# A change to a kernel

A Trainium2 kernel in raw Bass. Each change is traced through the code before it is run; then its result is given, and at the end why.

## The inputs

The reference program's inputs, by name, type and shape:

~~~text
x: float32 [64, 64, 256]
ctx_2048: float32 [64, 64, 256]
mask_Bx1xSxS2_ff0: float32 [64, 1, 64, 64]
mask_BxS2_ik0: int32 [64, 64]
L0_xattn_Wn: float32 [64, 64]
L0_xattn_bn: float32 [64]
L0_xattn_Wm: float32 [64, 64]
L0_xattn_bm: float32 [64]
L0_xattn_Wl: float32 [64, 64]
L0_xattn_bl: float32 [64]
L0_xattn_Wo: float32 [64, 64]
L0_xattn_bo: float32 [64]
L1_xattn_Wq: float32 [256, 256]
L1_xattn_bq: float32 [256]
L1_xattn_Wk: float32 [256, 64]
L1_xattn_bk: float32 [64]
L1_xattn_Wv: float32 [256, 64]
L1_xattn_bv: float32 [64]
L1_xattn_Wo: float32 [256, 256]
L1_xattn_bo: float32 [256]
L1_xattn_gamma: float32 [256]
L1_xattn_beta: float32 [256]
L2_xattn_q_w: float32 [256, 256]
L2_xattn_q_b: float32 [256]
L2_xattn_kv_w: float32 [256, 512]
L2_xattn_kv_b: float32 [512]
L2_xattn_out_w: float32 [256, 256]
L2_xattn_out_b: float32 [256]
L2_xattn_postnorm_w: float32 [256]
L2_xattn_mlp_w1: float32 [256, 1024]
L2_xattn_mlp_b1: float32 [1024]
L2_xattn_mlp_w2: float32 [1024, 256]
L2_xattn_mlp_b2: float32 [256]
L3_xattn_ln1_w: float32 [256]
L3_xattn_ln1_b: float32 [256]
L3_xattn_ln2_w: float32 [256]
L3_xattn_ln2_b: float32 [256]
L3_xattn_maa_x: float32 [256]
L3_xattn_maa_w1: float32 [256, 160]
L3_xattn_maa_w2: float32 [5, 32, 256]
L3_xattn_maa_stack: float32 [1, 5, 256]
L3_xattn_time_decay: float32 [256]
L3_xattn_td_w1: float32 [256, 64]
L3_xattn_td_w2: float32 [64, 256]
L3_xattn_u: float32 [32, 8, 1]
L3_xattn_Wr: float32 [256, 256]
L3_xattn_Wk: float32 [256, 256]
L3_xattn_Wv: float32 [256, 256]
L3_xattn_Wg: float32 [256, 256]
L3_xattn_Wo: float32 [256, 256]
L3_xattn_gn_w: float32 [256]
L3_xattn_gn_b: float32 [256]
L3_xattn_ffn_maa_k: float32 [256]
L3_xattn_ffn_maa_r: float32 [256]
L3_xattn_Wfk: float32 [256, 256]
L3_xattn_Wfr: float32 [256, 256]
L3_xattn_Wfv: float32 [256, 256]
~~~

## The kernel

This version passes the check below. Parts that the changes do not touch are left out, as marked.

~~~python
from contextlib import ExitStack
import concourse.bass as bass
from concourse import mybir
from concourse.alu_op_type import AluOpType as ALU
F32 = mybir.dt.float32
I32 = mybir.dt.int32
ACT = mybir.ActivationFunctionType
X = mybir.AxisListType.X
B, L, E = 64, 64, 256
NB = 8
NP = NB // 2
GROUPS = B // NB
TOK = NB * L
KT = E // 128
KVH, GQ, HD1 = 8, 4, 8
HD2, KEYS = 16, 2 * L
HPT = 128 // HD2
HID = 4 * E
HS = 8
NMIX, DM, DD = 5, 32, 64
LP = L + 1
SOFT = 6
MASKED = -1.0e30
def _vector_rows():
    rows, at = {}, 0
# ... lines 26 to 29 left out
        rows[name] = (at, n)
        at += n
    return rows, at
def build(nc, a, out):
    with ExitStack() as ctx:
        def sb(name, shape, dt=F32):
            return ctx.enter_context(nc.sbuf_tensor(name, shape, dt))
        sems = {}
        def sig(name):
            if name not in sems:
                sems[name] = ctx.enter_context(nc.semaphore(name))
            return sems[name]
        banks = [ctx.enter_context(nc.psum_tensor(f"bank{i}", [128, 512], F32)) for i in range(8)]
# ... lines 43 to 48 left out
        def fill(pe, ring, tile):
# ... lines 50 to 52 left out
            if n:
                pe.wait_ge(sig(f"bank{b}_free"), n)
            fills[b] = n + 1
            place[tile] = (b, n + 1)
            return banks[b], sig(f"bank{b}_full")
        def take(eng, tile):
            b, n = place[tile]
            eng.wait_ge(sig(f"bank{b}_full"), n)
            return banks[b], sig(f"bank{b}_free")
        def linker(eng, name):
            count = [0]
            def link(ins):
                count[0] += 1
                ins.then_inc(sig(name), 1)
                eng.wait_ge(sig(name), count[0])
# ... lines 68 to 71 left out
        pick = sb("pick", [128, HS, 128])
        kvmask = sb("kvmask", [128, KVH])
# ... lines 74 to 76 left out
        ones2 = sb("ones2", [128, 48])
        ones32 = sb("ones32", [128, 48])
        eps5 = sb("eps5", [128, 1])
        eps6 = sb("eps6", [128, 1])
# ... lines 81 to 86 left out
        wk1 = sb("wk1", [128, KT, KVH * HD1])
        wv1 = sb("wv1", [128, KT, KVH * HD1])
        wo1 = sb("wo1", [128, 2, E])
        wq2 = sb("wq2", [128, KT, E])
        wkv2 = sb("wkv2", [128, KT, 2 * E])
        wo2 = sb("wo2", [128, KT, E])
# ... lines 93 to 99 stand in the diff
        wt = {w: sb(f"t_{w}", [128, KT, E]) for w in SQUARE}
        row1 = sb("row1", [128, E])
        row2 = sb("row2", [128, E])
        row_b2 = sb("row_b2", [128, E])
        row_gamma = sb("row_gamma", [128, E])
# ... lines 105 to 111 stand in the diff
        mv = sb("mv", [128, 2 * NP, 2])
        rstd = sb("rstd", [128, 2 * NP])
        xh = c0
        xr = sb("xr", [128, NP, E])
        early = sb("early", [128, 11264])
        soft_ring = sb("soft_ring", [128, SOFT, 512])
        qring = sb("qring", [128, 2, KT, HPT // 2, L])
        seg_max = sb("seg_max", [128, SOFT, 8])
        vbd = sb("vbd", [128, NB, 4, 48])
# ... lines 121 to 123 left out
        late = sb("late", [128, 10856])
        x3 = sb("x3", [128, NP, E])
        edge = sb("edge", [128, 2, KT, NB])
# ... lines 127 to 145 left out
        soft = soft_ring[:, :, :]
# ... lines 147 to 154 left out
        pT1 = cut(early, 0, 2, 4, 2, GQ, L)
        pT2 = cut(early, 0, 4, 2, KT, 2, 128)
        attended = cut(early, 6144, 2, 2, 2 * L)
        over = cut(early, 6656, 2, 256)
        kT1 = cut(early, 0, NP, L)
        kbd = cut(early, 4096, NP, KVH, L)
        x1T = cut(early, 8192, 2, KT, 2, 2, L)
        q1 = cut(early, 9216, NP, GQ, L)
        k2T = cut(early, 4096, KT, NB, KEYS)
        q2T = cut(early, 7168, KT, NB, L)
        v2 = cut(early, 8192, NB, E // 32, 48)
        v2_flat = v2[:, :, :, :].rearrange("p b h n -> p (b h) n")
        v2_heads = v2_flat.rearrange("p h (s d) -> p h s d", d=HD2)[:, :, 0:3:2, :]
# ... lines 168 to 179 left out
        xf = cut(late, 9280, 2, TOK)
# ... lines 181 to 190 left out
        xcP = cut(late, 0, KT, NB, LP)
# ... lines 192 to 200 left out
        mask1_in = a["mask_Bx1xSxS2_ff0"].rearrange("(n b) o l s -> n (o l) b s", b=NB)
        mask2_in = a["mask_BxS2_ik0"].rearrange("(n b) s -> n b s", b=NB)
        s0_in = a["ctx_2048"].rearrange("b c t -> b (c t)")[:, 2 * E:2 * E + HS * E].rearrange(
            "(n b) (k p j) -> n k p b j", b=NB, k=KT, j=HS)
        LOG_EXP, TANH, GELU = "natural_log_exp_and_others", "exp_and_others", "gelu_apprx_tanh_and_others"
        def load_ahead(act, after, wait_for_context, wait_for_input):
            wait_for_context()
            act.dma_start(c0[:, :, :], c_in[after]).then_inc(sig("c0_in"), 16)
            for rows in (slice(0, 64), slice(64, 128)):
                act.dma_start(mask1[rows, :, :], mask1_in[after]).then_inc(sig("mask1_in"), 16)
            wait_for_input()
            act.dma_start(x0[:, :, :], x_in[after]).then_inc(sig("x0_in"), 16)
        def deviations_ahead(act, link):
            act.wait_ge(sig("stats0_ready"), 1)
            link(nc.scalar.activation(rstd[:, :], mv[:, :, 1], ACT.Ln, bias=eps5[:, :]))
            nc.scalar.activation(rstd[:, :], rstd[:, :], ACT.Exp, scale=-0.5).then_inc(sig("rstd0_ready"), 1)
        def normalize_ahead(dve, link):
# ... lines 218 to 229 left out
            for n in range(2 * NP):
                dst, src = (ch, c0) if n < NP else (xh0, x0)
                nc.vector.tensor_scalar(dst[:, n % NP, :], src[:, n % NP, :], mv[:, n, 0:1], rstd[:, n:n + 1],
                                        ALU.subtract, ALU.mult).then_inc(sig("ahead_ready"), 1)
        new_block()
        with nc.Block() as block:
            @block.gpsimd
            def _(pool):
                link = linker(pool, "pool_step")
# ... lines 239 to 252 stand in the diff
                    up = [[step, shape[0]]] + ([[0, shape[1]]] if len(shape) > 1 else [])
                    link(nc.gpsimd.memset(t, 1.0))
                    link(nc.gpsimd.affine_select(out=t, in_=t, compare_op=ALU.is_ge, fill=0.0, base=0,
                                                 pattern=pattern, channel_multiplier=1))
# ... lines 257 to 259 left out
                band(hmask[:, :], (HPT,), HD2, HD2)
# ... lines 261 to 277 left out
            def _(sp):
                sp.wait_ge(sig("zeroed"), 1)
                for w in conv:
                    for h in range(2):
                        sp.dma_start(conv[w][64 * h:64 * h + 64, 64 * h:64 * h + 64], a[f"L0_xattn_{w}"]).then_inc(sig("conv_in"), 16)
                for row, name in (("bn", "L0_xattn_bn"), ("bm", "L0_xattn_bm"), ("bl", "L0_xattn_bl"),
                                  ("bo", "L0_xattn_bo"), ("bk", "L1_xattn_bk")):
                    r = ROWS[row][0]
                    sp.dma_start(vrows[r:r + 1, :].rearrange("o (h c) -> o h c", h=2),
                                 a[name].rearrange("(o n c) -> o n c", o=1, n=1).broadcast_to([1, 2, 64])).then_inc(sig("rows_in"), 16)
                r = ROWS["bq"][0]
                for h in range(2):
                    sp.dma_start(vrows[r:r + GQ, 64 * h:64 * h + 64].rearrange("g (k d) -> g k d", d=HD1),
                                 a["L1_xattn_bq"].rearrange("(k g d) -> g k d", g=GQ, d=HD1)).then_inc(sig("rows_in"), 16)
                r = ROWS["bv"][0]
                for s in range(2):
                    sp.dma_start(vrows[r:r + 1, :].rearrange("o (j e) -> o j e", e=32)[:, :, 16 * s:16 * s + 16],
                                 a["L1_xattn_bv"].rearrange("(o j e) -> o j e", o=1, e=16)).then_inc(sig("rows_in"), 16)
                with nc.allow_non_contiguous_dma(reason="interleaved biases"):
                    for row, s in (("k_b", 0), ("v_b", 1)):
                        r, n = ROWS[row]
                        sp.dma_start(vrows[r:r + n, :].unsqueeze(2),
                                     a["L2_xattn_kv_b"].rearrange("(n p s) -> s n p", p=128, s=2)[s].unsqueeze(2)).then_inc(sig("rows_in"), 16)
                sp.wait_ge(sig("rows_in"), 16 * (5 + 2 + 2 + 2))
                sp.sem_inc(sig("rows_all"), 1)
                for t, name in ((row1, "L1_xattn_bo"), (row2, "L2_xattn_out_b"), (row_b2, "L2_xattn_mlp_b2"),
                                (row_gamma, "L1_xattn_gamma"), (cut(late, 1536, E), "L1_xattn_beta")):
                    sp.dma_start(t[:, :], a[name].rearrange("(o n) -> o n", o=1).broadcast_to([128, E])).then_inc(sig("spread_in"), 16)
                sp.wait_ge(sig("spread_in"), 80)
                sp.sem_inc(sig("spread_all"), 1)
            @block.scalar
            def _(act):
# ... lines 310 to 315 left out
                act.dma_start(wo2[:, :, :], a["L2_xattn_out_w"].rearrange("(k p) n -> p k n", p=128)).then_inc(sig("plain_in"), 16)
                for t, name in ((cut(late, 512, KT, E), "L1_xattn_Wq"), (wk1, "L1_xattn_Wk"), (wv1, "L1_xattn_Wv"), (wq2, "L2_xattn_q_w"),
                                (wkv2, "L2_xattn_kv_w"), (w1, "L2_xattn_mlp_w1"), (w2, "L2_xattn_mlp_w2"),
                                (maa1, "L3_xattn_maa_w1"), (td1, "L3_xattn_td_w1")):
                    act.dma_start(t[:, :, :], a[name].rearrange("(k p) n -> p k n", p=128)).then_inc(sig("plain_in"), 16)
                for j in range(4):
                    for s in range(2):
                        for k in range(2):
# ... lines 324 to 333 stand in the diff
                act.wait_ge(sig("plain_in"), 16 * (1 + 9 + 16 + 5 + 1))
                act.sem_inc(sig("plain_all"), 1)
            @block.tensor
            def _(pe):
                pe.wait_ge(sig("bands"), 1)
# ... lines 339 to 367 left out
            def _(dve):
# ... lines 369 to 371 left out
                nc.vector.tensor_tensor(kvmask[:, :], block8[:, 0:8, 0], block8[:, 8:16, 0], ALU.add)
                nc.vector.tensor_tensor(hmask4[:, :], hmask[:, 0:HPT // 2], hmask[:, HPT // 2:HPT], ALU.add)
                nc.vector.tensor_copy(ones2[:, 16:32], half[:, :, :].rearrange("p a b -> p (a b)"))
                link(nc.vector.scalar_tensor_tensor(out=center8[:, :], in0=flat8, scalar=-1.0 / HS, in1=ident[:, :], op0=ALU.mult, op1=ALU.add))
                for j in range(HS):
                    nc.vector.tensor_copy(pick[:, j, :].rearrange("p (h j) -> p h j", j=HS)[:, :, j], block8[:, :, j])
                normalize_ahead(dve, link)
                t, free = take(dve, "vec")
                link(nc.vector.tensor_copy(vec[:, :], t[:, 0:128]))
                dve.sem_inc(free, 1)
                for w in ("gn_w", "gn_b"):
                    r = ROWS[w][0]
                    nc.vector.tensor_scalar(vec[:, r:r + 2], vec[:, r:r + 2], 0.5, None, ALU.mult)
                bias = cut(late, 1024, 3, 128)
                for n, col in enumerate((v("bv"), v("v_b", 0), v("v_b", 1))):
                    ins = nc.vector.tensor_copy(bias[:, n, :], col.broadcast_to([128, 128]))
                ins.then_inc(sig("bias_spread"), 1)
                t, free = take(dve, "conv")
# ... lines 390 to 396 left out
                for k in range(KT):
                    nc.vector.tensor_copy(wq1[:, k, :, :].rearrange("p g (h d) -> p h g d", d=HD1),
                                          cut(late, 512, KT, KVH, GQ, HD1)[:, k])
                dve.wait_ge(sig("spread_all"), 1)
                t, free = take(dve, "row1")
                nc.vector.tensor_tensor(row1[:, :], t[:, 0:E], row1[:, :], ALU.add).then_inc(free, 1)
                t, free = take(dve, "row2")
                link(nc.vector.tensor_tensor(row2[:, :], t[:, 0:E], row2[:, :], ALU.add))
                dve.sem_inc(free, 1)
                for t in (row2, row_b2):
                    nc.vector.tensor_tensor(t[:, :], t[:, :], cut(late, 1536, E), ALU.add)
        def clear_all():
            nums = sorted(s.num for s in sems.values())
            with nc.Block() as between:
                @between.gpsimd
                def _(pool):
# ... lines 413 to 425 left out
        for stage in STAGES:
# ... lines 427 to 429 left out
        UNITS = 4 * NP
        A1 = U0 + 6
        A2 = A1 + UNITS + 5
        END = A2 + UNITS + 10
        def unit(i):
            if A1 <= i < A1 + UNITS:
                return i - A1
            return i - A2 + UNITS if A2 <= i < A2 + UNITS else -1
        def pair_of(i):
            return unit(i) // 4 if unit(i) >= 0 and unit(i) % 4 == 0 else -1
        def group_block(now, before, after):
# ... lines 441 to 448 left out
                    while count[0] <= max(due):
                        step()
                return step, rest
            with nc.Block() as block:
# ... lines 453 to 459 stand in the diff
                        for n in range(KT * HS):
                            k, j = n // HS, n % HS
                            sp.wait_ge(sig("vP_ready"), k + 1)
                            if n < 3:
                                sp.wait_ge(sig("tanh_g"), KT)
                            else:
                                sp.wait_ge(sig("kv_done"), n - 2)
                            sp.dma_start(vj[:, n % 3, :], vP[j::HS, k, :, :].rearrange("h b t -> h (b t)").unsqueeze(1).broadcast_to(
                                [16, HS, PT])).then_inc(sig(f"vj{n % 3}_in"), 16)
                        sp.wait_ge(sig("out_ready"), NP)
                        sp.dma_start(out_v[before], thn[:, :, :]).then_inc(sig("stored"), 16)
                        sp.wait_ge(sig("stored"), 16)
                @block.tensor
                def _(pe):
                    mm, tr = nc.tensor.matmul, nc.tensor.transpose
                    def product(tile, cols, terms, ring="turn"):
                        t, full = fill(pe, ring, tile)
                        for n, (lhsT, rhs) in enumerate(terms):
                            ins = mm(t[0:lhsT_cols(lhsT), 0:cols], lhsT, rhs, start=n == 0, stop=n == len(terms) - 1)
                        ins.then_inc(full, 1)
# ... lines 480 to 485 left out
                    def natural(tile, q, lhsT, rhs, ring="turn"):
                        t, full = fill(pe, ring, (tile, q))
                        for p in range(2):
                            for k, r in enumerate(rhs):
                                ins = mm(t[:, E * p:E * p + E], lhsT(2 * q + p, k), r, start=k == 0, stop=k == len(rhs) - 1)
# ... lines 491 to 498 stand in the diff
                        def mixed(n, w):
                            pe.wait_ge(sig("xm_ready"), KT * (n + 1))
                            square(w, lambda k: xm[:, (n + 1) % 2, k, :])
                        def project(w, moving):
# ... lines 503 to 506 left out
                            flip(stage, xh3, "late")
                        elif stage == "maa":
                            pe.wait_ge(sig("x1m_ready"), KT)
                            product("maaA", 512, [(maa1[:, k, 0:128], xm[:, 0, k, :]) for k in range(KT)], "late")
# ... lines 511 to 517 stand in the diff
                            product("td", 512, [(td1[:, k, :], xm[:, 1, k, :]) for k in range(KT)], "late")
# ... lines 519 to 525 stand in the diff
                            mixed(2, "Wv")
                        elif stage == "r":
                            mixed(3, "Wr")
                        elif stage == "g":
                            mixed(4, "Wg")
                        elif stage == "bonus":
                            for k in range(KT):
                                pe.wait_ge(sig("ruk_ready"), k + 1)
                                product((stage, k), 512, [(block8[:, :, :], ruk[:, k, :])], "late")
                        elif stage[0] == "scan":
                            n = stage[1] - 3
                            if 0 <= n < KT * HS:
# ... lines 538 to 540 left out
                                else:
                                    b, c = place["o3", k]
                                    t, full = banks[b], sig(f"bank{b}_full")
                                pe.wait_ge(sig("rs_ready"), n + 1)
                                mm(t[:, :], pick[:, j, :], rs[:, j % 2, :], start=j == 0, stop=j == HS - 1).then_inc(
                                    full if j == HS - 1 else sig("rs_used"), 1)
                        elif stage == "center":
                            for k in range(KT):
                                pe.wait_ge(sig("o3_ready"), k + 1)
                                product((stage, k), 512, [(center8[:, :], ruk[:, k, :])], "late")
                        elif stage == "variance":
                            for k in range(KT):
                                pe.wait_ge(sig("sq_ready"), k + 1)
                                product((stage, k), 512, [(block8[:, :, :], sq[:, k, :])], "late")
# ... lines 555 to 570 left out
                    if now is None:
# ... lines 572 to 574 left out
                    for q in range(2):
                        product(("mm", q), 512, [(conv["Wm"][:, :], ch[:, 2 * q:2 * q + 2, :])])
                    for q in range(2):
                        product(("mn", q), 512, [(conv["Wn"][:, :], xh0[:, 2 * q:2 * q + 2, :])])
# ... lines 579 to 776 left out
                def _(act):
                    link = linker(act, "act_step")
                    af = nc.scalar.activation
# ... lines 780 to 784 left out
                    def rsqrt(dst, src, eps, scale, name):
                        tables(LOG_EXP)
                        link(af(dst, src, ACT.Ln, bias=eps[:, :], scale=scale))
                        af(dst, dst, ACT.Exp, scale=-0.5).then_inc(sig(name), 1)
# ... lines 789 to 795 left out
                    def layer3(stage):
# ... lines 797 to 801 left out
                        elif stage == "turn":
                            for k in range(KT):
                                drain((stage, k), xaP[:, k, :, 1:LP], lambda t: batches(t[:, :]), ACT.Identity, "xaP_ready",
                                      bias=v("ln1_b", k), scale=v("ln1_w", k))
                        elif stage == "maa":
                            tables(TANH, GELU)
                            drain("maaA", xf[:, 0, :], whole, ACT.Tanh, "xf_ready")
                            drain("maaB", xf[0:DM, 1, :], lambda t: t[0:DM, :], ACT.Tanh, "xf_ready")
                        elif stage == "k":
                            for k in range(KT):
                                drain((stage, k), kP[:, k, :, 1:LP], lambda t: batches(t[:, :]), ACT.Identity, "kP_ready")
                        elif stage == "td":
                            tables(TANH, GELU)
                            drain("td", xf[64:64 + DD, 1, :], lambda t: t[0:DD, :], ACT.Tanh, "td_ready")
                        elif stage == "decay":
# ... lines 817 to 819 left out
                            for k in range(KT):
                                af(wP[:, k, :, 1:LP], wP[:, k, :, 1:LP], ACT.Exp, scale=-1.0).then_inc(sig("wP_ready"), 1)
                        elif stage == "v":
                            for k in range(KT):
                                drain((stage, k), vP[:, k, :, 1:LP], lambda t: batches(t[:, :]), ACT.Identity, "vP_ready")
                        elif stage == "r":
                            for k in range(KT):
                                drain((stage, k), rT[:, k, :], whole, ACT.Identity, "rT_ready")
# ... lines 828 to 835 left out
                        elif stage == "center":
                            for k in range(KT):
                                t, free = take(act, (stage, k))
                                af(ogT[:, k, :], t[:, :], ACT.Identity).then_inc(sig("oc_ready"), 1)
                                link(af(sq[:, k, :], t[:, :], ACT.Square))
                                act.sem_inc(free, 1)
                                act.sem_inc(sig("sq_ready"), 1)
                        elif stage == "variance":
                            tables(LOG_EXP)
                            for k in range(KT):
                                drain((stage, k), rgn[:, k, :], whole, ACT.Ln, "var_read", bias=eps5[:, :], scale=1.0 / HS)
                            for k in range(KT):
                                af(rgn[:, k, :], rgn[:, k, :], ACT.Exp, scale=-0.5).then_inc(sig("rgn_ready"), 1)
# ... lines 849 to 851 left out
                        elif stage == "turn 2":
                            for k in range(KT):
                                drain((stage, k), xcP[:, k, :, 1:LP], lambda t: batches(t[:, :]), ACT.Identity, "xcP_ready",
                                      bias=v("ln2_b", k), scale=v("ln2_w", k))
                        elif stage == "ffn k":
                            for k in range(KT):
                                drain((stage, k), kkT[:, k, :], whole, ACT.Relu, "fk_read")
                            for k in range(KT):
                                af(kkT[:, k, :], kkT[:, k, :], ACT.Square).then_inc(sig("kk_ready"), 1)
                        elif stage == "ffn r":
                            tables(TANH, GELU)
                            for q in range(2):
                                drain((stage, q), thn[:, 2 * q:2 * q + 2, :], lambda t: t[:, :].rearrange("p (n e) -> p n e", n=2),
                                      ACT.Tanh, "thn_ready", scale=0.5)
                    step, rest = beside(layer3)
                    tables(LOG_EXP)
                    if now is None:
                        rest()
                        return
                    for q in range(2):
                        t, free = take(act, ("mm", q))
                        link(af(mm0[:, 2 * q:2 * q + 2, :].rearrange("p n t -> p (n t)"), t[:, :], ACT.Identity, bias=v("bm")))
# ... lines 874 to 878 left out
                    for k in range(KT):
                        drain(("cT", k), hT[:, k, :, 0, :], lambda t: batches(t[:, :]), ACT.Identity, "cT_ready")
                    step()
                    def exps0(u):
                        tables(LOG_EXP, TANH)
                        t, free = take(act, ("s0", u))
                        act.wait_ge(sig("nmax0_ready"), u + 1)
                        if u >= SOFT:
                            act.wait_ge(sig("pT0_ready"), u - SOFT + 1)
                        for b in range(2):
                            ins = af(soft[:, u % SOFT, 256 * b:256 * b + 256], t[:, 256 * b:256 * b + 256], ACT.Exp,
                                     bias=nmax0[:, u, b:b + 1], accum_out=den0[:, u, b:b + 1])
                        link(ins)
                        act.sem_inc(free, 1)
                        act.sem_inc(sig("exp0"), 1)
                    def exps(u):
# ... lines 895 to 900 stand in the diff
                            g = 2 * (u // 2 % 2)
                            ins = af(pT1[:, (u // 4) % 2, :, u % 2, g:g + 2, :], t[:, :].rearrange("p (j g l) -> p j g l", j=4, g=2), ACT.Identity)
                        else:
                            ins = af(pT2[:, (u // 2) % 4, u % 2].rearrange("p h j l -> p (h j l)"), t[:, :], ACT.Identity)
                        ins.then_inc(sig("pT_ready"), 1)
                        act.wait_ge(sig("pT_ready"), u + 1)
                        act.sem_inc(free, 1)
                    def totals(c):
                        tables(LOG_EXP)
                        t, _ = take(act, ("attended", c))
                        if c >= 2:
                            act.wait_ge(sig("at_ready"), c - 1)
                        link(af(over[:, c % 2, :], t[:, 0:256], ACT.Ln))
                        af(over[:, c % 2, :], over[:, c % 2, :], ACT.Exp, scale=-1.0).then_inc(sig("over_ready"), 1)
                    def between(i):
                        for h in range(2):
                            r = slice(2 * h, 2 * h + 2)
                            if i == 4 * h + 11:
                                drain(("x1T", h), x1T[:, h].rearrange("p k n b l -> p (k n b l)"), lambda t: t[:, :], ACT.Identity, "x1T_ready")
                            if i == A1 + 8 * h + 15:
                                act.wait_ge(sig("stats1_ready"), h + 1)
                                rsqrt(rstd[:, r], mv[:, r, 1], eps6, 1.0, "rstd1_ready")
                            if i == A1 + 8 * h + 17:
                                t, free = take(act, ("lT", h))
                                for k in range(KT):
                                    ins = af(hT[:, k, 4 * h:4 * h + 4, 1, :], batches(t[:, 256 * k:256 * k + 256]), ACT.Identity,
                                             bias=v("beta", k), scale=v("gamma", k)).then_inc(sig("lT_ready"), 1)
                                act.wait_ge(sig("lT_ready"), KT * (h + 1))
                                act.sem_inc(free, 1)
                            if i == A1 + 8 * h + 19:
                                for k in range(KT):
                                    drain(("k2", k, h), k2T[:, k, 4 * h:4 * h + 4, :], lambda t: t[:, :].rearrange("p (b n) -> p b n", n=KEYS),
                                          ACT.Identity, "k2_ready", bias=v("k_b", k))
                            if i == A2 + 8 * h + 15:
                                for p in (2 * h, 2 * h + 1):
                                    act.wait_ge(sig("x_added"), NP + p + 1)
                                    link(af(xh[:, p, :], xr[:, p, :], ACT.Square, accum_out=stats[:, p, 0:1]))
                                rsqrt(rstd[:, r], stats[:, r, 0], eps6, 1.0 / E, "rstd2_ready")
                            if i == A2 + 8 * h + 17:
                                t, free = take(act, ("xnT", h))
                                for k in range(KT):
                                    af(xnT[:, h, k, :], t[:, 256 * k:256 * k + 256], ACT.Identity, scale=v("post", k)).then_inc(sig("xnT_ready"), 1)
                                act.wait_ge(sig("xnT_ready"), KT * (h + 1))
                                act.sem_inc(free, 1)
                    for i in range(END):
# ... lines 946 to 951 stand in the diff
                            act.wait_ge(sig("rden0_ready"), i)
                            s = soft[:, (i - 1) % SOFT, 256:512]
                            af(s, s, ACT.Identity, scale=rden0[:, i - 1, 1:2]).then_inc(sig("p0b_ready"), 1)
                        between(i)
                        if pair_of(i - 8) >= 0:
                            totals(pair_of(i - 8))
                        if unit(i) >= 0:
                            exps(unit(i))
# ... lines 960 to 974 left out
                def _(dve):
                    link = linker(dve, "dve_step")
                    tt, ts, stt = nc.vector.tensor_tensor, nc.vector.tensor_scalar, nc.vector.scalar_tensor_tensor
                    def filled(tile):
                        b, n = place[tile]
                        dve.wait_ge(sig(f"bank{b}_full"), n)
                    def batches(ap):
                        return ap.rearrange("p (b l) -> p b l", l=L)
# ... lines 983 to 992 left out
                    def normalize(dst, src, m, r, name):
                        for p in range(NP):
                            ts(dst[:, p, :], src[:, p, :], m[:, p, 0:1], r[:, p:p + 1], ALU.subtract, ALU.mult).then_inc(sig(name), 1)
                    def layer3(stage):
                        def mix(n, f):
                            if n:
                                filled({1: "maaB", 2: "td", 3: ("k", 1), 4: ("v", 1)}[n])
                            for k in range(KT):
                                t, free = take(dve, (stage, k))
                                m = xm[:, (n + 1) % 2, k, :]
                                link(stt(out=m, in0=t[:, :], scalar=v("maa", 2 * f + k), in1=sx[:, k, :], op0=ALU.add, op1=ALU.mult))
                                dve.sem_inc(free, 1)
                                tt(batches(m), batches(m), xaP[:, k, :, 1:LP], ALU.add).then_inc(sig("xm_ready"), 1)
                        def scan(n):
# ... lines 1007 to 1010 left out
                            nc.vector.tensor_tensor_scan(sj[:, n % 2, :], wP[:, k, :, :].rearrange("p b t -> p (b t)"), aj[:, n % 2, :], 0.0,
                                                         ALU.mult, ALU.add).then_inc(sig("sj_ready"), 1)
                        def read(n):
# ... lines 1014 to 1021 left out
                            tt(batches(rs[:, n % 2, :]), batches(rT[:, k, :]),
                               sj[:, n % 2, :].rearrange("p (b t) -> p b t", t=LP)[:, :, 0:L], ALU.mult).then_inc(sig("rs_ready"), 1)
# ... lines 1024 to 1033 left out
                        elif stage == "shift":
                            dve.wait_ge(sig("edge3_ready"), 1)
                            for k in range(KT):
# ... lines 1037 to 1039 left out
                                stt(out=batches(xm[:, 0, k, :]), in0=s, scalar=v("maa_x", k), in1=xaP[:, k, :, 1:LP],
                                    op0=ALU.mult, op1=ALU.add).then_inc(sig("x1m_ready"), 1)
# ... lines 1042 to 1044 left out
                        elif stage == "r u k":
# ... lines 1046 to 1049 left out
                            for k in range(KT):
                                link(stt(out=gg[:, k, :], in0=gg[:, k, :], scalar=1.0, in1=ruk[:, k, :], op0=ALU.add, op1=ALU.mult))
                                stt(out=batches(ruk[:, k, :]), in0=batches(rT[:, k, :]), scalar=v("u", k),
                                    in1=kP[:, k, :, 1:LP], op0=ALU.mult, op1=ALU.mult).then_inc(sig("ruk_ready"), 1)
# ... lines 1054 to 1067 left out
                        elif stage == "gate":
                            for k in range(KT):
# ... lines 1070 to 1073 left out
                                tt(ogT[:, k, :], ogT[:, k, :], gg[:, k, :], ALU.mult).then_inc(sig("ogT_ready"), 1)
# ... lines 1075 to 1084 left out
                        elif stage == "shift 2":
                            dve.wait_ge(sig("edge4_ready"), 1)
                            for k in range(KT):
# ... lines 1088 to 1090 left out
                                for dst, name in ((xk2, "k"), (xr2, "r")):
                                    stt(out=batches(dst[:, k, :]), in0=s, scalar=v(f"ffn_{name}", k), in1=xcP[:, k, :, 1:LP],
                                        op0=ALU.mult, op1=ALU.add).then_inc(sig(f"x{name}2_ready"), 1)
                        elif stage == "ffn v":
                            for q in range(2):
                                t, free = take(dve, (stage, q))
                                dve.wait_ge(sig("thn_ready"), q + 1)
                                th = flat(thn[:, 2 * q:2 * q + 2, :])
                                link(stt(out=th, in0=th, scalar=1.0, in1=t[:, :], op0=ALU.add, op1=ALU.mult))
                                dve.sem_inc(free, 1)
                                stt(out=th, in0=th, scalar=0.5, in1=flat(x4[:, 2 * q:2 * q + 2, :]),
                                    op0=ALU.mult, op1=ALU.add).then_inc(sig("out_ready"), 2)
                    step, rest = beside(layer3)
                    if now is None:
# ... lines 1105 to 1107 left out
                    for q in range(2):
                        t, free = take(dve, ("mn", q))
                        link(ts(flat(mn[:, 2 * q:2 * q + 2, :]), t[:, :], v("bn"), None, ALU.add))
# ... lines 1111 to 1113 left out
                    for q in range(2):
                        t, free = take(dve, ("ml", q))
# ... lines 1116 to 1120 left out
                    def layer0(i):
                        if i < U0:
                            t, _ = take(dve, ("s0", i))
# ... lines 1124 to 1128 left out
                        if 3 <= i < U0 + 3:
                            u = i - 3
                            t, free = take(dve, ("t0", u))
# ... lines 1132 to 1136 left out
                        if i >= 6 and (i - 6) % 2 == 0 and (i - 6) // 2 < NP:
                            p = (i - 6) // 2
                            t, free = take(dve, ("o0", p))
                            link(ts(mo[:, p, :], t[:, 0:E], v("bl"), None, ALU.add))
                            dve.sem_inc(free, 1)
                            dve.sem_inc(sig("mo_ready"), 1)
                        if i >= 8 and (i - 8) % 2 == 0 and (i - 8) // 2 < NP:
                            p = (i - 8) // 2
                            t, free = take(dve, ("x1", p))
                            link(stt(out=x0[:, p, :], in0=t[:, 0:E], scalar=v("bo"), in1=x0[:, p, :], op0=ALU.add, op1=ALU.add))
                            dve.sem_inc(free, 1)
                            dve.sem_inc(sig("x1_ready"), 1)
                    def cuts(u, ap):
                        return ap.rearrange("p (h s) -> p h s", h=KVH if u < UNITS else 4)
                    def masked(u):
                        t, free = take(dve, ("s", u))
                        if u >= SOFT:
# ... lines 1154 to 1165 stand in the diff
                        if b >= 2:
                            filled(("s", UNITS + 2 * b - 3))
                        tt(qring[:, b % 2, :, :, :], q2T[:, :, b, :].unsqueeze(2).broadcast_to([128, KT, HPT // 2, L]),
                           hmask4[:, :].unsqueeze(1).unsqueeze(3).broadcast_to([128, KT, HPT // 2, L]), ALU.mult).then_inc(sig("qring_ready"), 1)
                    def divide(c):
                        t, free = take(dve, ("attended", c))
# ... lines 1172 to 1174 left out
                        link(tt(attended[:, c % 2].rearrange("p g (b l) -> p b g l", b=2), t[:, 256:512].rearrange("p (b g l) -> p b g l", b=2, g=2),
                                over[:, c % 2, :].rearrange("p (b g l) -> p b g l", b=2, g=2), ALU.mult))
                        dve.sem_inc(free, 1)
                        dve.sem_inc(sig("at_ready"), 1)
                    def add(c):
                        t, free = take(dve, ("out", c))
                        p = c % NP
                        dve.wait_ge(sig("xr_ready"), c + 1)
                        link(tt(xr[:, p, :], t[:, 0:E], xr[:, p, :], ALU.add))
                        dve.sem_inc(free, 1)
                        dve.sem_inc(sig("x_added"), 1)
                    def normalized(i):
                        for h in range(2):
                            if i == A1 + 8 * h + 16:
                                dve.wait_ge(sig("rstd1_ready"), h + 1)
                                for p in (2 * h, 2 * h + 1):
                                    ts(xh[:, p, :], xr[:, p, :], mv[:, p, 0:1], rstd[:, p:p + 1], ALU.subtract, ALU.mult).then_inc(sig("xh1_ready"), 1)
                            if i == A2 + 8 * h + 16:
                                dve.wait_ge(sig("rstd2_ready"), h + 1)
                                for p in (2 * h, 2 * h + 1):
                                    ts(xh[:, p, :], xr[:, p, :], rstd[:, p:p + 1], None, ALU.mult).then_inc(sig("xh2_ready"), 1)
                    def between(i):
                        if i == U0 + 2:
                            t, free = take(dve, "k1")
                            link(ts(kT1[:, :, :].rearrange("p n s -> p (n s)"), t[:, 0:256], v("bk"), None, ALU.add))
                            dve.sem_inc(free, 1)
                            dve.sem_inc(sig("kT1_ready"), 1)
                        if i == U0 + 6:
                            t, free = take(dve, "v1")
                            for b in range(2):
                                for h in range(2):
                                    src = t[64 * b:64 * b + 64, 0:256].rearrange("p (n j h d) -> p h n j d", n=NP, h=2, d=HD1)[:, h]
                                    ins = nc.vector.tensor_copy(vbd[64 * h:64 * h + 64, b::2, :, 16 + 8 * h:24 + 8 * h], src)
                            link(ins)
                            dve.sem_inc(free, 1)
                        for h in range(2):
                            r = slice(2 * h, 2 * h + 2)
                            if i == 4 * h + 12:
                                t, free = take(dve, ("q1", h))
                                link(tt(q1[:, r, :, :], t[:, :].rearrange("p (g n l) -> p n g l", g=GQ, n=2),
                                        bq_rows.unsqueeze(1).unsqueeze(3).broadcast_to([128, 2, GQ, L]), ALU.add))
# ... lines 1216 to 1219 left out
                            if i == A1 + 8 * h + 18:
                                t, free = take(dve, ("q2", h))
                                for k in range(KT):
                                    ins = ts(q2T[:, k, 4 * h:4 * h + 4, :], batches(t[:, 256 * k:256 * k + 256]), v("q_b", k), None, ALU.add)
                                link(ins)
                                dve.sem_inc(free, 1)
                            if i == A1 + 8 * h + 20:
                                for p in (2 * h, 2 * h + 1):
                                    t, free = take(dve, ("v2", p))
                                    link(nc.vector.tensor_copy(v2_heads[:, 16 * p:16 * p + 16, :, :], t[:, :].rearrange("p (h s d) -> p h s d", s=2, d=HD2)))
# ... lines 1230 to 1234 left out
                    for i in range(END):
                        layer0(i)
                        if unit(i) >= 0 and unit(i) % 2 == 0:
                            masked(unit(i))
                            masked(unit(i) + 1)
                        if unit(i) >= 0:
                            largest(unit(i))
# ... lines 1242 to 1245 left out
                        if pair_of(i - 11) >= 0:
                            add(pair_of(i - 11))
                        between(i)
                        if A2 <= i < A2 + UNITS - 4 and (i - A2) % 2 == 1:
                            one_query((i - A2) // 2 + 2)
                    for _ in range(HID // 128):
# ... lines 1252 to 1254 left out
                    for q in range(2):
                        t, free = take(dve, ("y2", q))
                        dve.wait_ge(sig("xr3_ready"), NP)
                        link(tt(flat(x3[:, 2 * q:2 * q + 2, :]), t[:, :], flat(xr[:, 2 * q:2 * q + 2, :]), ALU.add))
# ... lines 1259 to 1262 left out
                def _(pool):
                    link = linker(pool, "pool_step")
                    tt, ts = nc.gpsimd.tensor_tensor, nc.gpsimd.tensor_scalar
                    def layer3(stage):
                        def products(n):
# ... lines 1268 to 1274 left out
                            tt(aj[:, n % 2, :], kP[:, k, :, :].rearrange("p b t -> p (b t)"), vj[:, n % 3, :], ALU.mult).then_inc(sig("kv_done"), 1)
                            pool.wait_ge(sig("kv_done"), n + 1)
                            nc.gpsimd.tensor_copy(aj[:, n % 2, :].rearrange("p (b t) -> p b t", t=LP)[:, :, 0], s0[:, k, :, n % HS]).then_inc(sig("aj_ready"), 1)
                        if stage == "turn":
                            for k in range(KT):
                                nc.gpsimd.tensor_copy(xaP[:, k, :, 0], edge[:, 1, k, :])
                                for t in (kP, vP, wP):
# ... lines 1282 to 1289 stand in the diff
                            products(stage[1] + 1)
                        elif stage == "normalize 2":
                            pool.wait_ge(sig("o3_ready"), KT)
                            for k in range(KT):
                                ins = nc.gpsimd.tensor_copy(xcP[:, k, :, 0], edge[:, 0, k, :])
# ... lines 1295 to 1297 left out
                    if now is None:
                        rest()
                        return
                    for _ in range(4):
                        step()
                    def subtract(u):
                        pool.wait_ge(sig("max"), u + 1)
                        segs = KVH if u < UNITS else 4
                        s = soft[:, u % SOFT, :].rearrange("p (h s) -> p h s", h=segs)
                        tt(s, s, seg_max[:, u % SOFT, 0:segs].unsqueeze(2).broadcast_to([128, segs, 512 // segs]),
                           ALU.subtract).then_inc(sig("sub"), 1)
                    for i in range(END):
                        step()
                        if i < U0:
                            pool.wait_ge(sig("rden0_ready"), i + 1)
                            s = soft[:, i % SOFT, 0:256]
                            ts(s, s, rden0[:, i, 0:1], None, ALU.mult).then_inc(sig("p0_ready"), 1)
                        if unit(i) >= 0:
                            subtract(unit(i))
                        for p in range(NP):
                            if i == U0 + 2 + p:
                                pool.wait_ge(sig("kT1_ready"), 1)
                                tt(kbd[:, p, :, :], kT1[:, p, :].unsqueeze(1).broadcast_to([128, KVH, L]),
                                   kvmask[:, :].unsqueeze(2).broadcast_to([128, KVH, L]), ALU.mult).then_inc(sig("kbd_ready"), 1)
                            if i == U0 + 5 + p:
                                pool.wait_ge(sig("x1_ready"), p + 1)
                                tt(xr[:, p, :], x0[:, p, :], row1[:, :], ALU.add).then_inc(sig("xr_ready"), 1)
                            if i == A1 + 8 * (p // 2) + 17:
                                pool.wait_ge(sig("xh1_ready"), p + 1)
                                link(tt(x0[:, p, :], xh[:, p, :], row_gamma[:, :], ALU.mult))
                                tt(xr[:, p, :], x0[:, p, :], row2[:, :], ALU.add).then_inc(sig("xr_ready"), 1)
                            if i == A2 + 8 * (p // 2) + 17:
                                pool.wait_ge(sig("xh2_ready"), p + 1)
                                tt(xr[:, p, :], x0[:, p, :], row_b2[:, :], ALU.add).then_inc(sig("xr3_ready"), 1)
                        if i == A1 + UNITS:
# ... lines 1333 to 1339 stand in the diff
                    rest()
                    pool.wait_ge(sig("xnT_ready"), KT)
                    for s in range(2):
                        ins = nc.gpsimd.tensor_copy(edge[:, s, :, :], hT[:, :, :, 0, s])
                    link(ins)
# ... lines 1345 to 1351 left out
_OUT = (B, L, E)
# ... lines 1353 to 1366 left out
~~~

## The check

Each version is built for the chip and then run in the instruction-level simulator with its race detector on. The run must end, and the outputs must be finite and agree with the reference within bounds. A version can fail by a data race, a semaphore race, a deadlock, NaN or inf, wrong values, a read of memory that it has not written, or a refusal by the build. The simulator fills memory that was never written with NaN and refuses most reads of bytes that still belong to an earlier tile.

## Change 1, to the kernel above

~~~diff
--- before.py
+++ after.py
@@ -93,7 +93,7 @@
         w1 = sb("w1", [128, KT, HID])
         w2 = sb("w2", [128, HID // 128, E])
         maa1 = sb("maa1", [128, KT, NMIX * DM])
-        maa2 = sb("maa2", [128, NMIX, E])
+        maa2 = sb("maa2", [128, 2, E])
         td1 = sb("td1", [128, KT, DD])
         td2 = sb("td2", [128, E])
         SQUARE = ("Wr", "Wk", "Wv", "Wg", "Wo", "Wfk", "Wfr", "Wfv")
@@ -105,7 +105,7 @@
         x0 = sb("x0", [128, NP, E])
         c0 = sb("c0", [128, NP, E])
         mask1 = sb("mask1", [128, NB, L])
-        mask2 = sb("mask2", [128, NB, KEYS])
+        mask2 = sb("mask2", [128, NB, L])
         s0 = sb("s0", [128, KT, NB, HS])
         hT = sb("hT", [128, KT, NB, 2, L])
         stats = sb("stats", [128, 2 * NP, 6])
@@ -239,14 +239,13 @@
                 link(nc.gpsimd.memset(vrows, 0.0))
                 for w in conv.values():
                     nc.gpsimd.memset(w[:, :], 0.0)
-                for t in (maa2, td2, vbd, pick, ones2):
+                for t in (vbd, pick, ones2):
                     nc.gpsimd.memset(t[:, :] if len(t.shape) == 2 else t[tuple([slice(None)] * len(t.shape))], 0.0)
                 nc.gpsimd.memset(eps5[:, :], 1e-5)
-                nc.gpsimd.memset(eps6[:, :], 1e-6)
                 nc.gpsimd.memset(ones32[:, 0:16], 1.0)
                 nc.gpsimd.memset(ones32[:, 16:32], 0.0)
                 nc.gpsimd.memset(ones32[:, 32:48], 1.0)
-                link(nc.gpsimd.memset(mask2[:, :, :], 0.0))
+                link(nc.gpsimd.memset(eps6[:, :], 1e-6))
                 pool.sem_inc(sig("zeroed"), 1)
                 def band(t, shape, step, width):
                     pattern = [[-step, shape[0]]] + ([[0, shape[1]]] if len(shape) > 1 else [])
@@ -324,10 +323,9 @@
                             r = 32 * j + 16 * s + 8 * k
                             act.dma_start(wo1[r:r + 8, :, :], a["L1_xattn_Wo"].rearrange("(k g d) n -> k d g n", g=GQ, d=HD1)[
                                 2 * j + k][:, 2 * s:2 * s + 2, :]).then_inc(sig("plain_in"), 16)
-                act.dma_start(maa2[:, 0, :][0:32], a["L3_xattn_maa_w2"][0]).then_inc(sig("plain_in"), 16)
-                for f in range(1, NMIX):
+                for f in range(NMIX):
                     r = 32 * (f % 4)
-                    act.dma_start(maa2[r:r + 32, f, :], a["L3_xattn_maa_w2"][f]).then_inc(sig("plain_in"), 16)
+                    act.dma_start(maa2[r:r + 32, f // 4, :], a["L3_xattn_maa_w2"][f]).then_inc(sig("plain_in"), 16)
                 act.dma_start(td2[64:64 + DD, :], a["L3_xattn_td_w2"]).then_inc(sig("plain_in"), 16)
                 deviations_ahead(act, link)
                 act.wait_ge(sig("mask1_in"), 32)
@@ -453,7 +451,7 @@
                 @block.sync
                 def _(sp):
                     if now is not None:
-                        sp.dma_start(mask2[:, :, 0:L].bitcast(I32), mask2_in[now].unsqueeze(0).broadcast_to([128, NB, L])).then_inc(sig("mask2_in"), 16)
+                        sp.dma_start(mask2[:, :, :].bitcast(I32), mask2_in[now].unsqueeze(0).broadcast_to([128, NB, L])).then_inc(sig("mask2_in"), 16)
                     if before is not None:
                         for k in range(KT):
                             sp.dma_start(s0[:, k, :, :], s0_in[before][k]).then_inc(sig("s0_in"), 16)
@@ -491,8 +489,9 @@
                         ins.then_inc(full, 1)
                     def layer3(stage):
                         def mix(f):
+                            rows = slice(32 * (f % 4), 32 * (f % 4) + 32)
                             for m in range(KT):
-                                product((stage, m), 512, [(maa2[:, f, 128 * m:128 * m + 128], xf[:, f // 4, :])], "late")
+                                product((stage, m), 512, [(maa2[rows, f // 4, 128 * m:128 * m + 128], xf[rows, f // 4, :])], "late")
                         def square(w, moving):
                             for m in range(KT):
                                 product((stage, m), 512, [(wt[w][:, k, 128 * m:128 * m + 128], moving(k)) for k in range(KT)], "late")
@@ -511,7 +510,6 @@
                             product("maaB", 512, [(maa1[:, k, 128:160], xm[:, 0, k, :]) for k in range(KT)], "late")
                         elif stage[0:3] == "mix":
                             pe.wait_ge(sig("xf_ready"), 2)
-                            pe.wait_ge(sig("xf_zero"), 1)
                             mix(MIXES[int(stage[4])])
                         elif stage == "td":
                             pe.wait_ge(sig("xm_ready"), KT)
@@ -519,7 +517,7 @@
                         elif stage == "decay":
                             pe.wait_ge(sig("td_ready"), 1)
                             for m in range(KT):
-                                product((stage, m), 512, [(td2[:, 128 * m:128 * m + 128], xf[:, 1, :])], "late")
+                                product((stage, m), 512, [(td2[64:64 + DD, 128 * m:128 * m + 128], xf[64:64 + DD, 1, :])], "late")
                         elif stage == "k":
                             mixed(1, "Wk")
                         elif stage == "v":
@@ -895,6 +893,11 @@
                         tables(LOG_EXP, TANH)
                         act.wait_ge(sig("sub"), u + 1)
                         af(soft[:, u % SOFT, :], soft[:, u % SOFT, :], ACT.Exp).then_inc(sig("exp"), 1)
+                    def open_keys(u):
+                        t, _ = take(act, ("s", u))
+                        act.wait_ge(sig("masked2"), u - UNITS + 1)
+                        af(soft[:, u % SOFT, :].rearrange("p (h s) -> p h s", h=4)[:, :, L:KEYS], t[:, :].rearrange("p (h s) -> p h s", h=4)[:, :, L:KEYS],
+                           ACT.Identity, scale=1.0 / HD2).then_inc(sig("open2"), 1)
                     def turned(u):
                         t, free = take(act, ("t", u))
                         if u < UNITS:
@@ -946,6 +949,9 @@
                         step()
                         if unit(i - 3) >= 0:
                             turned(unit(i - 3))
+                        if unit(i) >= UNITS and unit(i) % 2 == 0:
+                            open_keys(unit(i))
+                            open_keys(unit(i) + 1)
                         if i < U0:
                             exps0(i)
                         if 1 <= i < U0 + 1:
@@ -1154,12 +1160,22 @@
                             dve.wait_ge(sig("pT_ready"), u - SOFT + 1)
                         if u == UNITS:
                             dve.wait_ge(sig("mask2_ready"), 1)
-                        mask, segs, n = (mask1[:, 2 * (u // 4) + u % 2, :], KVH, L) if u < UNITS else (mask2[:, (u - UNITS) // 2, :], 4, KEYS)
-                        stt(out=cuts(u, soft[:, u % SOFT, :]), in0=cuts(u, t[:, :]), scalar=HD1 ** -0.5 if u < UNITS else 1.0 / HD2,
-                            in1=mask.unsqueeze(1).broadcast_to([128, segs, n]), op0=ALU.mult, op1=ALU.add).then_inc(free, 1)
+                        if u >= UNITS:
+                            mask = mask2[:, (u - UNITS) // 2, :].unsqueeze(1).broadcast_to([128, 4, L])
+                            stt(out=cuts(u, soft[:, u % SOFT, :])[:, :, 0:L], in0=cuts(u, t[:, :])[:, :, 0:L], scalar=1.0 / HD2, in1=mask,
+                                op0=ALU.mult, op1=ALU.add).then_inc(sig("masked2"), 1)
+                            return
+                        mask = mask1[:, 2 * (u // 4) + u % 2, :].unsqueeze(1).broadcast_to([128, KVH, L])
+                        stt(out=cuts(u, soft[:, u % SOFT, :]), in0=cuts(u, t[:, :]), scalar=HD1 ** -0.5, in1=mask,
+                            op0=ALU.mult, op1=ALU.add).then_inc(free, 1)
                     def largest(u):
                         b, k = place["s", u]
-                        dve.wait_ge(sig(f"bank{b}_free"), k)
+                        if u >= UNITS:
+                            dve.wait_ge(sig("masked2"), u - UNITS + 1)
+                            dve.wait_ge(sig("open2"), u - UNITS + 1)
+                            dve.sem_inc(sig(f"bank{b}_free"), 1)
+                        else:
+                            dve.wait_ge(sig(f"bank{b}_free"), k)
                         nc.vector.tensor_reduce(seg_max[:, u % SOFT, 0:KVH if u < UNITS else 4], cuts(u, soft[:, u % SOFT, :]),
                                                 X, ALU.max).then_inc(sig("max"), 1)
                     def one_query(b):
@@ -1282,8 +1298,6 @@
                                     ins = nc.gpsimd.memset(t[:, k, :, 0], 0.0)
                             link(ins)
                             pool.sem_inc(sig("edge3_ready"), 1)
-                            link(nc.gpsimd.memset(xf[32:64, 1, :], 0.0))
-                            pool.sem_inc(sig("xf_zero"), 1)
                         elif stage == "bonus":
                             products(0)
                         elif stage[0] == "scan" and stage[1] + 1 < KT * HS:
@@ -1333,7 +1347,7 @@
                             nc.gpsimd.memset(v2_flat[:, :, 16:32], 0.0).then_inc(sig("v2_zero"), 1)
                         if i == A1:
                             pool.wait_ge(sig("mask2_in"), 16)
-                            m = mask2[:, :, 0:L]
+                            m = mask2[:, :, :]
                             ts(m, m.bitcast(I32), 0, MASKED, ALU.is_equal, ALU.mult).then_inc(sig("mask2_ready"), 1)
                     for _ in range(2 + HID // 128):
                         step()
~~~

### Trace

**Step 1. Hunks in order.**
- H1: `maa2` goes from [128, 5, 256] to [128, 2, 256].
- H2: `mask2` goes from [128, 8, 128] to [128, 8, 64].
- H3: the memsets of `maa2`, `td2` and `mask2` go; the `eps6` memset becomes the linked one before `zeroed`.
- H4: five `maa2` DMAs to rows `32*(f%4)`, slot `f // 4`, on `plain_in`.
- H5: the `mask2` DMA fills the whole tile.
- H6: the `mix` matmuls take 32-row slices of `maa2` and `xf`.
- H7: PE no longer waits on `xf_zero`.
- H8: the `decay` matmul takes rows 64:128 of `td2` and `xf`.
- H9, H10: new ACT `open_keys(u)` reads bank ("s", u), waits `masked2`, writes `soft` columns L:KEYS, increments `open2`.
- H11: for u ≥ UNITS, `masked` covers columns 0:L and increments `masked2`; `largest` waits `masked2` and `open2`, then frees the bank.
- H12: Pool's `xf[32:64, 1, :]` memset and `xf_zero` go.
- H13: Pool converts all of `mask2`.

**Step 2. Space and DMA count.** SBUF shrinks by 3·1024 + 8·64·4 = 5120 bytes per partition. The DMA count was 1 + 4 and is 5, so `16 * (1 + 9 + 16 + 5 + 1)` = 512 still matches.

**Step 3. Are unwritten bytes of `maa2`, `td2` or `xf` read?**
- f=0: rows 0:32, slot 0. f=2: rows 64:96, slot 0. f=3: rows 96:128, slot 0. f=4: rows 0:32, slot 1. H4 writes exactly these blocks and H6 reads exactly these.
- `drain("maaA", xf[:, 0, :], ...)` writes all 128 rows of slot 0. `drain("maaB", xf[0:DM, 1, :], ...)` writes rows 0:32 of slot 1. The wait `xf_ready >= 2` covers both.
- `decay` reads `td2[64:128]`, loaded by `td2[64:64 + DD, :]`, and `xf[64:128, 1, :]`, written by the `td` drain behind `td_ready`.

Rows 32:64 of slot 1 have no reader left in the printed lines. Before the change the other rows met zero weights, so the sums are unchanged.

**Step 4. Are the short matmuls legal?** `lhsT` is [32, 128] and `rhs` is [32, 512], both starting at partition 0, 32, 64 or 96. The output fills 128 partitions of one bank. The Trainium skill, "TensorE: Matmul & The Clock Gate", states that the row tile position follows the operands' start partition at 0/32/64/96, and both operands agree here. `decay` has K=64 at partition 64. Each product is one matmul with start and stop set, in a bank taken through `fill` after `bank{b}_free`. Two row tiles therefore never write one bank together. `lhsT_cols` is left out.

**Step 5. Does removing the `xf` memset and `xf_zero` unorder anything?** One PE wait goes, `xf_zero >= 1`. It told PE that Pool's "turn" stage had finished. The `mix` operands are `maa2` and `xf`, which Pool no longer writes. PE still waits `x1m_ready` at "maa", which DVE raises after `edge3_ready`, so Pool's remaining "turn" writes stay ahead of PE. The `pool_step` count is kept by the linker's own counter, so one link fewer shifts both sides together.

**Step 6. `zeroed` and `mask2`.** The number of links in the setup is unchanged, and the link still sits on the last memset. The memsets ahead of it are a subset of the earlier ones. `mask2` is fully written by the DMA, 8×64 int32, then converted in place after `mask2_in >= 16`. DVE reads it after `mask2_ready` at u == UNITS. No byte depended on the removed memset except columns 64:128, which no longer exist.

**Step 7. Counts.** UNITS = 16. At i = A2, u = 16, DVE runs `masked(16)` and `masked(17)`, raising `masked2` to 1 and 2. ACT runs `open_keys(16)`, waiting for 1, and `open_keys(17)`, waiting for 2; `open2` becomes 1, then 2. `largest(16)` waits for 1 and 1, and `largest(17)` at i+1 waits for 2 and 2. In the middle, u = 24 needs 9. At the end, u = 31 needs 16, and 16 increments exist. Each semaphore has one engine incrementing it, on its datapath instructions. The Trainium skill, "PSUM — Partial Sum Buffer", gives the ScalarE and VectorE queues as strict FIFO. Both names are created through `sig`, so they land in `sems`; the body of `clear_all` is left out.

**Step 8. Do DVE and ACT collide on bank ("s", u)?** ACT reads only after `masked2 >= u - UNITS + 1`, which is attached to DVE's read of that bank. While ACT reads bank u, DVE may read the tile of u+1. That tile cannot share the bank, because `fill` waits for a free that comes only after `open2`. `largest` issues `sem_inc(bank_free)` after both waits, once per tile as before, so PE overwrites only after both reads complete.

**Step 9. Does ACT's new write to `soft` overrun the slot's earlier user?** At u = 16 the slot is 4, last used by u = 10. `masked(16)` waits `pT_ready >= 11`, raised by `turned(10)`, which drains PE's product of that slot. ACT follows `masked2`, so it inherits this order. ACT's own `exps(10)` on that slot precedes PE's read. At u = 31 the slot is 1 and the wait is `pT_ready >= 26`. DVE's half 0:64 and ACT's half 64:128 of each segment are disjoint. The reduce waits for both halves, Pool's `subtract` waits `max`, and `exps` waits `sub`. Values agree, since the old mask there was zero: t/16 + 0 equals Identity with scale 1/16.

**Step 10. Deadlock on ACT's order?** At trip i with u even, ACT runs `turned(u-3)`, `open_keys(u)`, `open_keys(u+1)`, and later `exps(u)`. `masked(u+1)` needs `pT_ready >= u-4`, that is `turned(u-5)` from trip i-2 or earlier, which is already done. `exps(u)` already depended on `masked(u+1)` through `largest(u)`, `max` and `sub`. DVE's `largest(u)` now needs ACT past `turned(u-3)` and past `step()` of trip i. DVE's `masked(u+2)` at trip i+2 already needed `turned(u-3)`. The tile ("t", u-3) needs `exps(u-3)`, which is earlier on ACT.

**Step 11. The later free.** The bank of u = 16 is freed within trip A2, before ACT's `between` and `totals`. The bank of u = 17 is freed at the start of DVE's trip A2+1, where it was freed in trip A2 before. A cycle would need a PE fill into that bank ahead of a tile that DVE takes late in trip A2. It would also arise if ACT's `step()` at trip i needed DVE's step of the same trip after `largest`. PE's loop (lines 579 to 776), the ring sizes and `beside` are left out. The printed lines show no cycle.

**Step 12. Weighing.** Steps 3, 6 and 9 find every read written first, Step 7 finds matching counts, and Steps 4 and 8 find legal operands and separated bank accesses. The remaining exposures are a deadlock through the delayed free and a builder refusal of the 32-row slices; neither follows from a printed line. The riskiest new access is ACT's read of bank ("s", u) beside DVE. It is closed by `act.wait_ge(sig("masked2"), u - UNITS + 1)` and by the `open2` wait ahead of the free. The version is expected to pass.

Verdict before the run: it passes the check (chance of passing: 66 in 100).

### Result

The version passed the check.

## Why change 1 passed

A near version failed with a data race:

~~~text
PsumBankConflict: PSUM bank conflict (core 0): DVE READ(bank0) and the earlier Activation READ(bank0) both use PSUM bank 0, partitions 0-31, and nothing orders them: the earlier instruction is Activation instruction #123 and engine DVE is only synchronized with Activation instructions through #120.
Prior Instruction I-1753 : ACT Activation wait:S[bank0_full]>=13 out=[dt.float32@soft_ring_set+2112:[[3072, 128], [128, 4], [1, 64]]] in=[dt.float32@bank0_set+64:[[512, 128], [128, 4], [1, 64]], 0, 0.0625, 0] func=ActivationFunctionType.Identity  update:S[open2]++1
[cut]
~~~

From that version to this one:

~~~diff
--- before.py
+++ after.py
@@ -896,4 +896,5 @@
                     def open_keys(u):
                         t, _ = take(act, ("s", u))
+                        act.wait_ge(sig("masked2"), u - UNITS + 1)
                         af(soft[:, u % SOFT, :].rearrange("p (h s) -> p h s", h=4)[:, :, L:KEYS], t[:, :].rearrange("p (h s) -> p h s", h=4)[:, :, L:KEYS],
                            ACT.Identity, scale=1.0 / HD2).then_inc(sig("open2"), 1)
~~~

The riskiest place is the score bank ("s", u) for u ≥ UNITS. It now has two readers: DVE's `masked` on columns 0:L and ACT's `open_keys` on columns L:KEYS of each segment. The Trainium skill, "PSUM — Partial Sum Buffer", states that two engines on one bank and quadrant collide, read against read and on disjoint columns too. The message applies the same rule.

The near version lacked `act.wait_ge(sig("masked2"), u - UNITS + 1)`, so ACT's read waited only on `bank{b}_full`, and no wait ordered the two reads against each other. Its prior instruction I-1753 is `open_keys`: Identity, scale 0.0625 = 1/HD2, source `bank0_set+64`, update `open2`. Its output offset 2112 = 4·512 + 64 is slot 4, which fits u = 16, 22 or 28. The DVE reader is cut from the message and is likely the `stt` in `masked`.

Here the wait is met by `.then_inc(sig("masked2"), 1)` on that `stt`, so ACT reads after DVE has finished. `largest` frees the bank only after `masked2` and `open2`, so PE refills it after both reads. In the earlier kernel DVE's `stt` was the only printed reader of that tile. The version was not run on a chip.

The trace in hindsight. Step 8 decided it, naming the `masked2` wait and the free behind `open2`. Two details of the trace are false, and neither changes the verdict. Step 3 says that H4 writes exactly the blocks it lists, but the list leaves out f=1, which is rows 32:64 of slot 0; `for f in range(NMIX)` loads that block as well. Step 10 says that `masked(u+2)` already needed `turned(u-3)`, but that call waits `pT_ready >= u-3`, which `turned(u-4)` raises; it is `masked(u+3)`, in the same trip i+2, that needs `turned(u-3)`.

Steps 4 and 11 rested on left-out lines: `lhsT_cols`, PE's loop, the ring sizes and `beside`. Step 7 rested on the left-out `clear_all` body. The `edge3_ready` wait and the `x1m_ready` increment that Step 5 rests on are printed. Step 9's link from tile ("t", u) to the `soft` slot is inferred, since that PE code is not printed.

The pass settles both open doubts for the build and the simulator: the build accepted the 32-row slices, and the delayed free caused no deadlock. On a chip both are not run.

To carry over. When the evacuation of one PSUM tile is split between ScalarE and VectorE and both read one bank and quadrant, check that one read waits for the other to complete, even for disjoint columns. Check also that the bank's free follows both reads.
